# A change to a kernel

A Trainium2 kernel in raw Bass. Each change is traced through the code before it is run; then its result is given, and at the end why.

## The inputs

From the reference program:

~~~python
kernel_name = 'mk_decoder_postln_d2_seqx_r8_528cd2'
~~~

The reference program's inputs, by name, type and shape:

~~~text
x: float32 [16, 64, 128]
ctx_1024: float32 [16, 64, 128]
L0_attn_qkv_w: float32 [128, 384]
L0_attn_qkv_b: float32 [384]
L0_attn_out_w: float32 [128, 128]
L0_attn_out_b: float32 [128]
L0_attn_g_attn: float32 [128]
L0_attn_b_attn: float32 [128]
L0_attn_g1: float32 [128]
L0_attn_b1: float32 [128]
L0_attn_g2: float32 [128]
L0_attn_b2: float32 [128]
L0_attn_w_ctx: float32 [128, 128]
L0_attn_w_x: float32 [128, 128]
L0_attn_b_inl: float32 [128]
L0_attn_ff_w1: float32 [128, 512]
L0_attn_ff_b1: float32 [512]
L0_attn_ff_w2: float32 [512, 128]
L0_attn_ff_b2: float32 [128]
L0_xattn_Wq: float32 [128, 128]
L0_xattn_Wkv: float32 [128, 16]
L0_xattn_Wo: float32 [128, 128]
L0_ffn_w1: float32 [512, 128]
L0_ffn_conv_w: float32 [512, 1, 3]
L0_ffn_conv_b: float32 [512]
L0_ffn_w2: float32 [128, 512]
L1_attn_w_qkv: float32 [16, 3, 128, 64]
L1_attn_w_o: float32 [1024, 128]
L1_xattn_w_q: float32 [128, 128]
L1_xattn_w_k: float32 [128, 128]
L1_xattn_w_v: float32 [128, 128]
L1_xattn_w_o: float32 [128, 128]
L1_ffn_wq: float32 [128, 128]
L1_ffn_wk: float32 [128, 128]
L1_ffn_wv: float32 [128, 128]
L1_ffn_wo: float32 [128, 128]
L1_ffn_w_router: float32 [128, 8]
L1_ffn_wg: float32 [8, 128, 384]
L1_ffn_wu: float32 [8, 128, 384]
L1_ffn_wd: float32 [8, 384, 128]
L1_ffn_g1: float32 [128]
L1_ffn_g2: float32 [128]
~~~

## The kernel

This version passes the check below. Parts that the changes do not touch are left out, as marked.

~~~python
from contextlib import ExitStack, contextmanager
import numpy as np
import concourse.bass as bass
# ... lines 4 to 9 stand in the diff
AX = mybir.AxisListType.X
P = 128
B, S, D = 16, 64, 128
NTOK = B * S
NT = NTOK // P
HALF = NTOK // 2
TH = NT // 2
H, HD = 16, 8
FF = 512
NC = FF // P
NP1, N1 = 8, 64
NE, HID = 8, 384
HC = HID // P
NPAR = 14 + 2 * NC
ROUND = 1.5 * 2.0**23
# ... lines 25 to 28 left out
        self.current, self.past, self.stage = [], [], 0
    def sb(self, name, shape, dt=F32):
        self.buf[name] = self.stack.enter_context(self.nc.sbuf_tensor(name, [P, *shape], dt))
        return self.buf[name]
    def __getitem__(self, name):
        return self.buf[name]
def stage_semaphores(nc, ch, *names):
    sems = [nc.alloc_semaphore(f"{n}_{ch.stage}") for n in names]
    ch.current += sems
    return sems
@contextmanager
def stage_block(nc, ch):
    if ch.past:
        nc.clear_and_free_semaphores(ch.past)
    with nc.Block() as block:
        yield block
    ch.past, ch.current = ch.current, []
    ch.stage += 1
def tile_cols(t, n=P):
    return bass.ds(t * n, n)
def load_inputs(nc, ch, ins, cst):
    def line(v):
        return v.rearrange("(a n) -> a n", a=1)
# ... lines 52 to 178 stand in the diff
    with ExitStack() as st:
        stats_done, agg_done, var_done, root_done, normed, turned, stored = stage_semaphores(
            nc, ch, "stats_done", "agg_done", "var_done", "root_done", "normed", "turned", "stored")
        block = st.enter_context(stage_block(nc, ch))
        @block.vector
        def _(dve):
            for t in range(NT):
                dve.bn_stats(ch["stats"][:, t, :], src[:, t, :]).then_inc(stats_done, 1)
# ... lines 187 to 190 left out
            if rms:
                dve.tensor_tensor(var[:, :], mv[:, :, 0], mv[:, :, 0], ALU.mult).then_inc(var_done, 1)
                dve.wait_ge(var_done, 1)
                dve.scalar_tensor_tensor(out=var[:, :], in0=var[:, :], scalar=eps, in1=mv[:, :, 1], op0=ALU.add,
                                         op1=ALU.add).then_inc(var_done, 1)
# ... lines 196 to 206 left out
        def _(pool):
            pool.wait_ge(var_done, 2)
            pool.tensor_tensor(rstd[:, :], var[:, :], ch["minus_half"][:, :], ALU.pow).then_inc(root_done, 1)
        if featT is not None:
            @block.tensor
            def _(pe):
                for half in range(2):
                    for i in range(TH):
                        t = half * TH + i
                        pe.wait_ge(normed, t + 1)
                        mm = pe.transpose(psum[:, half, i * P:(i + 1) * P], dst[:, t, :], ch["identf"][:, :])
                    mm.then_inc(turned, 1)
            @block.scalar
            def _(act):
                for half in range(2):
                    act.wait_ge(turned, half + 1)
                    cols = featT[:, half * HALF:(half + 1) * HALF]
                    scale = par[:, gain:gain + 1] if gain is not None else 1.0
                    bias = par[:, shift:shift + 1] if shift is not None else 0.0
                    act.activation(cols, psum[:, half, :], ACT.Identity, scale=scale, bias=bias).then_inc(stored, 1)
                act.wait_ge(stored, 2)
        if out is not None:
            @block.sync
            def _(sp):
                rows = out.rearrange("(t b) s d -> (b s) t d", b=2)
                for half in range(2):
                    sp.wait_ge(normed, TH * (half + 1))
                    sp.dma_start(rows[:, half * TH:(half + 1) * TH, :], dst[:, half * TH:(half + 1) * TH, :])\
                        .then_inc(stored, 16)
                sp.wait_ge(stored, 32)
def small_qkv(nc, ch, wq, wk, wv, srcq, srckv, bias=False, rotated=None):
    psum, par = ch["psum"], ch["params"]
# ... lines 239 to 241 left out
    with ExitStack() as st:
        qk_done, qk_kept, v_done, v_kept, rot_done, rot_kept, mixed, mixed_k = stage_semaphores(
            nc, ch, "qk_done", "qk_kept", "v_done", "v_kept", "rot_done", "rot_kept", "mixed", "mixed_k")
        block = st.enter_context(stage_block(nc, ch))
# ... lines 246 to 256 left out
        def _(pe):
            four(pe, (wq, wk), qk_done)
            for half in range(2):
                for i in range(TH):
                    mm = pe.matmul(psum[:, 4 + half, i * P:(i + 1) * P], srckv[:, tile_cols(half * TH + i)], wv,
                                   start=True, stop=True)
                mm.then_inc(v_done, 1)
            if rotated is not None:
                four(pe, rotated, rot_done, qk_kept)
        @block.scalar
        def _(act):
            for n in range(4):
                act.wait_ge(qk_done, n + 1)
                act.activation(QK[n // 2][:, n % 2, :], psum[:, n, :], ACT.Identity,
                               bias=par[:, 10 + n:11 + n] if bias else 0.0).then_inc(qk_kept, 1)
# ... lines 272 to 278 left out
        def _(dve):
# ... lines 280 to 284 left out
                    dve.tensor_tensor(v, p, ch["rows"][:, 0, :].unsqueeze(1).to_broadcast([P, TH, D]), ALU.add)\
# ... lines 286 to 288 left out
            if rotated is not None:
                for n in range(4):
# ... lines 291 to 293 left out
                    dve.tensor_tensor(x, x, ch["cos"][:, :].unsqueeze(1).to_broadcast([P, NT, S]), ALU.mult)\
# ... lines 295 to 297 left out
                    dve.tensor_tensor(x, x, r, ALU.add).then_inc(mixed, 1)
                dve.wait_ge(mixed, 8)
            dve.wait_ge(v_kept, 2)
        if rotated is not None:
            @block.gpsimd
            def _(pool):
                for n in range(4):
                    r = ch["rot"][:, n, :].rearrange("p (t s) -> p t s", s=S)
# ... lines 306 to 312 stand in the diff
    pad, AT = ch["pad"], ch["AT"]
    with ExitStack() as st:
        (keys_spread, query_placed, scores_done, max_done, pad_max, centred, exp_done, pad_done, sum_done, sum_pad,
         inverse_done, probs_done, turned, turned_kept, values_placed, pv_done, out_kept) = stage_semaphores(
# ... lines 317 to 319 left out
        block = st.enter_context(stage_block(nc, ch))
        def rounds(eng, before, step):
            before()
            step(0, 0)
            with eng.Fori(0, NT // 2 - 2) as i:
                step(2 * i + 1, 1)
                step(2 * i + 2, 0)
            for t in range(NT - 3, NT):
# ... lines 328 to 333 stand in the diff
                pool.wait_ge(scores_done, t + 1)
                k = ch["KP"][:, :, tile_cols(t, S)]
                pool.tensor_tensor(Kx[:, s, :, :, :], k.unsqueeze(2).to_broadcast([P, 2, 8, S]),
                                   ch["head_of"][:, :].unsqueeze(1).unsqueeze(3).to_broadcast([P, 2, 8, S]),
                                   ALU.mult).then_inc(keys_spread, 1)
            def normalise(t, s):
                pool.wait_ge(inverse_done, t + 1)
                pool.wait_ge(turned, t + 1)
# ... lines 342 to 344 left out
            def before():
                pool.sem_inc(probs_done, 2)
# ... lines 347 to 355 left out
        def _(act):
            def place_query(t, s):
                act.wait_ge(scores_done, t + 1)
                for b in range(2):
                    rows = slice(64 * b, 64 * b + 64)
                    act.activation(Qd[rows, s, :, 64 * b:64 * b + 64], ch["QP"][rows, :, tile_cols(t, S)], ACT.Copy)\
                        .then_inc(query_placed, 1)
            def place_values(t, s):
                act.wait_ge(pv_done, t + 1)
                for b in range(2):
                    for odd in range(2):
                        src = ch["V"][64 * b:64 * b + 64, bass.ds(t, 1), :].rearrange(
                            "p a (g m o d) -> p (a g) m o d", g=4, m=2, o=2)[:, :, :, odd, :]
                        dst = Vd[64 * odd:64 * odd + 64, s, b, :, :].rearrange("p g (a d) -> p g a d", d=HD)
# ... lines 370 to 486 left out
def project_add(nc, ch, wo, dst, adds, featT=None, feat_bias=None):
    psum, AT = ch["psum"], ch["AT"]
# ... lines 489 to 491 left out
        block = st.enter_context(stage_block(nc, ch))
# ... lines 493 to 520 left out
            def _(act):
                for half in range(2):
                    act.wait_ge(feat_done, half + 1)
                    act.activation(featT[:, half * HALF:(half + 1) * HALF], psum[:, 2 + half, :], ACT.Identity,
                                   bias=ch["params"][:, feat_bias:feat_bias + 1]).then_inc(feat_kept, 1)
                act.wait_ge(feat_kept, 2)
def inner_steps(nc, ch, steps=8, dt=0.1):
    psum, xs, ctx = ch["psum"], ch["XT"], ch["LT"]
# ... lines 529 to 535 left out
        block = st.enter_context(stage_block(nc, ch))
# ... lines 537 to 539 left out
        def _(pe):
            with pe.Fori(0, steps) as i:
                for h in range(2):
                    pe.wait_ge(tanh_done[h], i + 1)
                    pe.matmul(psum[:, h, :], ch["wctx"][:, :], half_of(ctx, h), start=True, stop=False)
                    pe.wait_ge(state_done[h], i + 1)
                    pe.matmul(psum[:, h, :], ch["wx"][:, :], half_of(xs, h), start=False, stop=True)\
                        .then_inc(pre_done[h], 1)
        @block.scalar
        def _(act):
            def parts(h, i):
                act.wait_ge(state_done[h], i + 1)
                act.wait_ge(drift_done[h], i + 1)
                act.activation(slowed[:, h, :], w[:, h, :], ACT.Copy, scale=1.0 - dt).then_inc(parts_done[h], 1)
                act.activation(pulled[:, h, :], half_of(xs, h), ACT.Copy, scale=dt * dt).then_inc(parts_done[h], 1)
# ... lines 555 to 596 left out
def turn_add(nc, ch, featT, dst, add):
    psum = ch["psum"]
    with ExitStack() as st:
        turned, added = stage_semaphores(nc, ch, "turned", "added")
        block = st.enter_context(stage_block(nc, ch))
        @block.tensor
        def _(pe):
            for half in range(2):
                for i in range(TH):
                    mm = pe.transpose(psum[:, half, i * P:(i + 1) * P], featT[:, tile_cols(half * TH + i)],
                                      ch["identf"][:, :])
                mm.then_inc(turned, 1)
        @block.vector
        def _(dve):
            for half in range(2):
                dve.wait_ge(turned, half + 1)
                cols = slice(half * TH, (half + 1) * TH)
                dve.tensor_tensor(dst[:, cols, :], psum[:, half, :].rearrange("p (t d) -> p t d", d=D),
                                  add[:, cols, :], ALU.add).then_inc(added, 1)
            dve.wait_ge(added, 2)
def gelu_mlp(nc, ch, x0, x2, dst):
    psum, XT = ch["psum"], ch["XT"]
    with ExitStack() as st:
# ... lines 620 to 654 stand in the diff
                cols = slice(half * TH, (half + 1) * TH)
# ... lines 656 to 661 stand in the diff
    dve.tensor_scalar(tmp, tmp, ROUND + 127.0, ROUND - 128.0, ALU.min, ALU.max).then_inc(chain, 1)
    dve.wait_ge(chain, at + 2)
    return dve.tensor_scalar(dst, tmp, -ROUND, None, ALU.add)
def quantized_ffn(nc, ch, x, dst):
    psum, identf, identb = ch["psum"], ch["identf"], ch["identb"]
    wT = ch["wternT"]
    w1T, w2T = wT[:, 0, :], wT[:, 1, :].rearrange("p (c d) -> p c d", d=D)
    with ExitStack() as st:
        def sb(n, shape, dt=F32):
            return st.enter_context(nc.sbuf_tensor(n, [P, *shape], dt))
# ... lines 672 to 677 left out
        (chain, x_quantized, x_turned, x_kept, rows_done, rows_kept, hid_done, grid_done, centre_done, conv_done,
         silu_done, h_turned, h_quantized, hq_turned, hq_kept, down_done, added) = stage_semaphores(
# ... lines 680 to 682 left out
        block = st.enter_context(stage_block(nc, ch))
# ... lines 684 to 691 left out
        def _(dve):
            n = 0
            def own(ins):
                nonlocal n
                ins.then_inc(chain, 1)
                n += 1
                dve.wait_ge(chain, n)
# ... lines 699 to 702 left out
            own(dve.tensor_scalar(back[:, 0, :], amax[:, 0, :], ch["wmean"][:, 0:1], 1.0 / 127.0, ALU.mult, ALU.mult))
# ... lines 704 to 733 left out
                own(dve.tensor_scalar(back[:, 1, t:t + 1], amax[:, 1, t:t + 1], ch["wmean"][:, 1:2], 1.0 / 127.0,
                                      ALU.mult, ALU.mult))
# ... lines 736 to 814 left out
def wide_attention(nc, ch, w_qkv, w_o, dst):
    psum, XT = ch["psum"], ch["XT"]
    Pr, PT, mx, den, rden = (ch[n] for n in ("Pr", "PT", "mx", "den", "rden"))
    with ExitStack() as st:
        def sb(n, shape):
            return st.enter_context(nc.sbuf_tensor(n, [P, *shape], F32))
        W, Wo = sb("W", [2, 3, 2, N1]), sb("Wo", [2, D])
        QK, Vp, ctx = sb("QK", [2, 2, NTOK]), sb("Vp", [2, 2, NT, N1]), sb("ctx", [2, NTOK])
        loaded = stage_semaphores(nc, ch, "loaded0", "loaded1")
# ... lines 824 to 830 left out
        block = st.enter_context(stage_block(nc, ch))
# ... lines 832 to 839 left out
        def _(sp):
            def load(j, s):
                sp.wait_ge(v_done, 2 * j + 2)
                for par in range(2):
                    h = 2 * j + par
                    sp.dma_start(W[:, s, :, par, :], w_qkv[bass.ds(h, 1)].rearrange("h a v n -> v (h a) n"))\
                        .then_inc(loaded[s], 16)
                sp.wait_ge(out_done, j + 1)
                sp.dma_start(Wo[:, s, :], w_o[bass.ds(j * P, P), :]).then_inc(loaded_out[s], 16)
            load(0, 0)
            load(1, 1)
            with sp.Fori(1, NP1 // 2) as i:
                load(2 * i, 0)
                load(2 * i + 1, 1)
# ... lines 854 to 969 left out
        def _(pool):
            def step(j, i, s, one, two):
                pool.wait_ge(inverse_done, j + 1)
                pool.tensor_tensor(Pr[:, s, :, :], Pr[:, s, :, :], rden[:, s, :].unsqueeze(2).to_broadcast([P, 16, S]),
                                   ALU.mult).then_inc(probs_done, 1)
            pairs(pool, lambda: None, step)
        @block.vector
        def _(dve):
# ... lines 978 to 987 left out
            def before():
                dve.sem_inc(centred, 1)
                dve.sem_inc(ctx_kept, 4)
                dve.sem_inc(added, 2)
                centre(0, 0)
            def step(j, i, s, one, two):
                dve.wait_ge(exp_done, j + 1)
                dve.tensor_reduce(den[:, s, :], Pr[:, s, :, :], AX, ALU.add).then_inc(sum_done, 1)
                dve.wait_ge(sum_done, j + 1)
                dve.reciprocal(rden[:, s, :], den[:, s, :]).then_inc(inverse_done, 1)
                dve.wait_ge(pv_done, j + 3)
                dve.wait_ge(out_done, j + 1)
                for half in range(2):
                    dve.tensor_copy(ctx[:, s, half * HALF:(half + 1) * HALF], psum[:, half, :])\
                        .then_inc(ctx_kept, 1)
                if one:
                    centre(j + 1, 1 - s)
                dve.wait_ge(out_done, j + 3)
                for half in range(2):
                    rows = dst[:, half * TH:(half + 1) * TH, :]
                    dve.wait_ge(added, 2 * j + half + 1)
# ... lines 1009 to 1071 stand in the diff
        def units(eng, step):
            with eng.Fori(0, NE // 2 - 1) as i:
                for k in range(4):
# ... lines 1075 to 1106 stand in the diff
                pe.wait_ge(added, 4 * u + 4)
                for i4 in range(TH):
                    for c in range(HC):
                        mm = pe.matmul(psum[:, 6 + k % 2, i4 * P:(i4 + 1) * P], prod[:, k % 2, c, tile_cols(i4)],
                                       Wd[:, s, c, :], start=(c == 0), stop=(c == HC - 1))
                mm.then_inc(down_done, 1)
            def step(u, i, k, ahead):
# ... lines 1114 to 1119 stand in the diff
        @block.scalar
        def _(act):
            def gate(u, k):
                for c in range(HC):
# ... lines 1124 to 1129 stand in the diff
        @block.vector
        def _(dve):
            def multiply(u, k):
                dve.wait_ge(down_done, u + 1)
                for c in range(HC):
                    dve.wait_ge(silu_done, 3 * u + c + 4)
                    dve.wait_ge(up_done, 3 * u + c + 1)
                    dve.tensor_tensor(prod[:, k % 2, c, :], psum[:, HC + c, :], sg[:, c, :], ALU.mult)\
                        .then_inc(prod_done, 1)
            def add(u, i, k):
# ... lines 1140 to 1142 left out
                for i4 in range(TH):
                    t = half * TH + i4
                    dve.scalar_tensor_tensor(out=dst[:, t, :], in0=psum[:, 6 + half, i4 * P:(i4 + 1) * P],
                                             scalar=comb[:, t, bass.ds(2 * i + k // 2, 1)], in1=dst[:, t, :],
                                             op0=ALU.mult, op1=ALU.add).then_inc(added, 1)
            def step(u, i, k, ahead):
                if ahead:
# ... lines 1150 to 1155 stand in the diff
def decoder(nc, ins, cst, out):
    with ExitStack() as stack:
        ch = Chip(nc, stack)
        ch.buf["psum"] = stack.enter_context(nc.psum_tensor("psum", [P, 8, 512], F32))
# ... lines 1160 to 1179 left out
        ch.sb("identf", [P])
        ch.sb("identb", [P], BF16)
        ch.sb("ones", [P])
        ch.sb("causal", [S], BF16)
        ch.sb("causalf", [S])
        ch.sb("head_of", [8])
        ch.sb("iota8", [NE])
        ch.sb("cos", [S])
        ch.sb("sin", [S])
        ch.sb("wqkv0", [3 * D])
# ... lines 1190 to 1195 stand in the diff
        ch.sb("bw1", [NC, D])
        ch.sb("bw2", [FF])
        ch.sb("wtern", [2, FF], BF16)
        ch.sb("wternT", [2, FF], BF16)
        ch.sb("convw", [NC, 3])
        ch.sb("absum", [2])
        ch.sb("wmean", [2])
        ch.sb("winv", [2])
        ch.sb("ywo", [4, D])
        ch.sb("yw", [4 * D])
        ch.sb("mrot", [2, D])
        ch.sb("wrout", [NE])
        ch.sb("comb", [NT, NE])
        ch.sb("rows", [3, D])
        ch.sb("prow", [P])
        ch.sb("params", [NPAR])
        X, R, A, XT, CT, LT = (ch[n] for n in ("X", "R", "A", "XT", "CT", "LT"))
        load_inputs(nc, ch, ins, cst)
# ... lines 1214 to 1220 stand in the diff
        turn_add(nc, ch, XT, A, A)
        norm(nc, ch, A, R, XT, gain=4, shift=5)
        gelu_mlp(nc, ch, X, A, R)
        norm(nc, ch, R, X, XT)
        small_qkv(nc, ch, ch["xwq"][:, :], ch["xwkr"][:, 0, :], ch["xwkr"][:, 1, :], XT, CT)
        small_attention(nc, ch, zero_keys=2 * S)
# ... lines 1227 to 1232 left out
        yw = ch["yw"]
# ... lines 1234 to 1236 left out
        norm(nc, ch, R, X)
        norm(nc, ch, X, R, XT, gain=8, eps=1e-6, rms=True)
        small_qkv(nc, ch, ch["mwq"][:, :], ch["mwk"][:, :], ch["mwv"][:, :], XT, XT,
                  rotated=(ch["mrot"][:, 0, :], ch["mrot"][:, 1, :]))
# ... lines 1241 to 1251 stand in the diff
        block = st.enter_context(stage_block(nc, ch))
        @block.vector
        def _(dve):
            dve.tensor_tensor(dst[:, :, :], dst[:, :, :], add[:, :, :], ALU.add).then_inc(added, 1)
            dve.wait_ge(added, 1)
def constants():
# ... lines 1258 to 1261 left out
    return {
# ... lines 1263 to 1265 left out
        "iota8": np.tile(np.arange(NE, dtype=np.float32), (P, 1)),
# ... lines 1267 to 1269 left out
def kernel(**inputs):
# ... lines 1271 to 1275 left out
    arrays, ins, cst = {}, {}, {}
# ... lines 1277 to 1286 left out
~~~

## The check

Each version is built for the chip and then run in the instruction-level simulator with its race detector on. The run must end, and the outputs must be finite and agree with the reference within bounds. A version can fail by a data race, a semaphore race, a deadlock, NaN or inf, wrong values, a read of memory that it has not written, or a refusal by the build. The simulator fills memory that was never written with NaN and refuses most reads of bytes that still belong to an earlier tile.

## Change 1, to the kernel above

~~~diff
--- before.py
+++ after.py
@@ -4,6 +4,7 @@
 from concourse import mybir
 F32 = mybir.dt.float32
 BF16 = mybir.dt.bfloat16
+F32R = mybir.dt.float32r
 U32 = mybir.dt.uint32
 ALU = mybir.AluOpType
 ACT = mybir.ActivationFunctionType
@@ -52,127 +53,83 @@
     def row(v):
         return v.rearrange("(a n) -> a n", a=1).to_broadcast([P, v.shape[0]])
     prow = ch["prow"]
-    plain = [
+    first = [
         (ch["X"][:, :, :], ins["x"].rearrange("(t b) s d -> (b s) t d", b=2)),
         (ch["identf"][:, :], cst["identf"]),
-        (ch["A"][:, :, :], ins["ctx_1024"].rearrange("(t b) s d -> (b s) t d", b=2)),
+        (ch["wqkv0"][:, :], ins["L0_attn_qkv_w"]),
         (ch["causalf"][:, :], cst["causal"]), (ch["head_of"][:, :], cst["head_of"]),
-        (ch["cos"][:, :], cst["cos"]), (ch["sin"][:, :], cst["sin"]),
-        (ch["wqkv0"][:, :], ins["L0_attn_qkv_w"]), (ch["wo0"][:, :], ins["L0_attn_out_w"]),
+        (ch["rows"][:, 0, :], row(ins["L0_attn_qkv_b"][2 * D:3 * D])),
+    ]
+    for n, name in enumerate(["L0_attn_g_attn", "L0_attn_b_attn", "L0_attn_g1", "L0_attn_b1", "L0_attn_g2",
+                              "L0_attn_b2", "L0_attn_b_inl", "L0_attn_out_b", "L1_ffn_g1", "L1_ffn_g2"]):
+        first.append((prow[n:n + 1, :], line(ins[name])))
+    for n in range(4):
+        for b in range(2):
+            first.append((prow[10 + n:11 + n, 64 * b:64 * b + 64], line(ins["L0_attn_qkv_b"][64 * n:64 * n + 64])))
+    first.append((prow[14:14 + NC, :], ins["L0_attn_ff_b1"].rearrange("(c p) -> c p", p=P)))
+    first.append((prow[14 + NC:NPAR, :], ins["L0_ffn_conv_b"].rearrange("(c p) -> c p", p=P)))
+    later = [
+        (ch["wo0"][:, :], ins["L0_attn_out_w"]),
+        (ch["rows"][:, 1, :], row(ins["L0_attn_out_b"])),
         (ch["wctx"][:, :], ins["L0_attn_w_ctx"]), (ch["wx"][:, :], ins["L0_attn_w_x"]),
         (ch["ffw1"][:, :], ins["L0_attn_ff_w1"]),
         (ch["ffw2"][:, :, :], ins["L0_attn_ff_w2"].rearrange("(c p) d -> p c d", p=P)),
+        (ch["rows"][:, 2, :], row(ins["L0_attn_ff_b2"])),
+        (ch["C"][:, :, :], ins["ctx_1024"].rearrange("(t b) s d -> (b s) t d", b=2)),
         (ch["xwq"][:, :], ins["L0_xattn_Wq"]), (ch["xwkv"][:, :], ins["L0_xattn_Wkv"]),
         (ch["xwo"][:, :], ins["L0_xattn_Wo"]),
         (ch["bw1"][:, :, :], ins["L0_ffn_w1"].rearrange("(c p) d -> p c d", p=P)),
         (ch["bw2"][:, :], ins["L0_ffn_w2"]),
         (ch["convw"][:, :, :], ins["L0_ffn_conv_w"].rearrange("(c p) a k -> p c (a k)", p=P)),
+        (ch["cos"][:, :], cst["cos"]), (ch["sin"][:, :], cst["sin"]),
+        (ch["iota8"][:, :], cst["iota8"]),
         (ch["ywo"][:, 0, :], ins["L1_xattn_w_q"]), (ch["ywo"][:, 1, :], ins["L1_xattn_w_k"]),
         (ch["ywo"][:, 2, :], ins["L1_xattn_w_v"]), (ch["ywo"][:, 3, :], ins["L1_xattn_w_o"]),
         (ch["mwq"][:, :], ins["L1_ffn_wq"]), (ch["mwk"][:, :], ins["L1_ffn_wk"]),
         (ch["mwv"][:, :], ins["L1_ffn_wv"]), (ch["mwo"][:, :], ins["L1_ffn_wo"]),
         (ch["wrout"][:, :], ins["L1_ffn_w_router"]),
-        (ch["iota8"][:, :], cst["iota8"]),
-        (ch["rows"][:, 0, :], row(ins["L0_attn_qkv_b"][2 * D:3 * D])),
-        (ch["rows"][:, 1, :], row(ins["L0_attn_out_b"])),
-        (ch["rows"][:, 2, :], row(ins["L0_attn_ff_b2"])),
     ]
-    for n, name in enumerate(["L0_attn_g_attn", "L0_attn_b_attn", "L0_attn_g1", "L0_attn_b1", "L0_attn_g2",
-                              "L0_attn_b2", "L0_attn_b_inl", "L0_attn_out_b", "L1_ffn_g1", "L1_ffn_g2"]):
-        plain.append((prow[n:n + 1, :], line(ins[name])))
-    for n in range(4):
-        for b in range(2):
-            plain.append((prow[10 + n:11 + n, 64 * b:64 * b + 64], line(ins["L0_attn_qkv_b"][64 * n:64 * n + 64])))
-    plain.append((prow[14:14 + NC, :], ins["L0_attn_ff_b1"].rearrange("(c p) -> c p", p=P)))
-    plain.append((prow[14 + NC:NPAR, :], ins["L0_ffn_conv_b"].rearrange("(c p) -> c p", p=P)))
+    for e in range(2):
+        for n, name in enumerate(("L1_ffn_wg", "L1_ffn_wu")):
+            later.append((ch["We"][:, e, n * HID:(n + 1) * HID], ins[name][e]))
+        later.append((ch["Wd"][:, e, :, :], ins["L1_ffn_wd"][e].rearrange("(c p) d -> p c d", p=P)))
+    ch.arriving, ch.all_arrived = nc.alloc_semaphore("arriving"), 16 * len(later)
     with ExitStack() as st:
-        loaded, small_done, absum_done, total_done, scaled, ternary, turned, kept, ctx_turned, ones_set = stage_semaphores(
-            nc, ch, "loaded", "small_done", "absum_done", "total_done", "scaled", "ternary", "turned", "kept",
-            "ctx_turned", "ones_set")
+        loaded, small_done, ones_set, turned, kept = stage_semaphores(
+            nc, ch, "loaded", "small_done", "ones_set", "turned", "kept")
         psum = ch["psum"]
         block = st.enter_context(stage_block(nc, ch))
-        all_loaded = 16 * len(plain)
+        all_loaded = 16 * len(first)
         @block.sync
         def _(sp):
-            for dst, src in plain[0::2]:
+            for dst, src in first[0::2]:
                 sp.dma_start(dst, src).then_inc(loaded, 16)
+            for dst, src in later:
+                sp.dma_start(dst, src).then_inc(ch.arriving, 16)
         @block.gpsimd
         def _(pool):
             pool.memset(ch["minus_half"][:, :], -0.5).then_inc(small_done, 1)
             pool.memset(ch["Qd"][:, :, :, :], 0.0).then_inc(small_done, 1)
             pool.memset(ch["Vd"][:, :, :, :, :], 0.0).then_inc(small_done, 1)
-            pool.wait_ge(small_done, 3)
             pool.wait_ge(loaded, all_loaded)
-            for m in range(2):
-                pool.tensor_copy(ch["xwkr"][:, m, :].rearrange("p (h d) -> p h d", d=HD),
-                                 ch["xwkv"][:, m * HD:(m + 1) * HD].unsqueeze(1).to_broadcast([P, H, HD]))\
-                    .then_inc(small_done, 1)
-            for m, w in enumerate(("mwq", "mwk")):
-                src = ch[w][:, :].rearrange("p (h r d) -> p h r d", r=2, d=HD // 2)
-                dst = ch["mrot"][:, m, :].rearrange("p (h r d) -> p h r d", r=2, d=HD // 2)
-                pool.tensor_scalar(dst[:, :, 0, :], src[:, :, 1, :], -1.0, None, ALU.mult).then_inc(small_done, 1)
-                pool.tensor_copy(dst[:, :, 1, :], src[:, :, 0, :]).then_inc(small_done, 1)
-            pool.wait_ge(small_done, 9)
             pool.tensor_copy(ch["identb"][:, :], ch["identf"][:, :]).then_inc(small_done, 1)
             pool.tensor_copy(ch["causal"][:, :], ch["causalf"][:, :]).then_inc(small_done, 1)
-            pool.wait_ge(small_done, 11)
+            pool.wait_ge(small_done, 5)
         @block.scalar
         def _(act):
-            for dst, src in plain[1::2]:
+            for dst, src in first[1::2]:
                 act.dma_start(dst, src).then_inc(loaded, 16)
-            for half in range(2):
-                act.wait_ge(ctx_turned, half + 1)
-                act.activation(ch["CT"][:, half * HALF:(half + 1) * HALF], psum[:, half, :], ACT.Copy).then_inc(kept, 1)
-            act.wait_ge(ctx_turned, 3)
-            act.activation(ch["yw"][:, :], psum[:, 2, :], ACT.Copy).then_inc(kept, 1)
-            act.wait_ge(ctx_turned, 4)
+            act.wait_ge(turned, 1)
             act.activation(ch["params"][:, :], psum[:, 6, 0:NPAR], ACT.Copy).then_inc(kept, 1)
-            act.wait_ge(kept, 4)
+            act.wait_ge(kept, 1)
         @block.vector
         def _(dve):
             dve.memset(ch["ones"][:, :], 1.0).then_inc(ones_set, 1)
-            dve.wait_ge(loaded, all_loaded)
-            dve.tensor_reduce(ch["absum"][:, 0:1], ch["bw1"][:, :, :].rearrange("p c d -> p (c d)"), AX, ALU.add,
-                              apply_absolute_value=True).then_inc(absum_done, 1)
-            dve.tensor_reduce(ch["absum"][:, 1:2], ch["bw2"][:, :], AX, ALU.add,
-                              apply_absolute_value=True).then_inc(absum_done, 1)
-            dve.wait_ge(total_done, 1)
-            dve.tensor_scalar(ch["wmean"][:, :], psum[:, 3, 0:2], 1.0 / (FF * D), 1e-5, ALU.mult, ALU.max)\
-                .then_inc(scaled, 1)
-            dve.wait_ge(scaled, 1)
-            dve.reciprocal(ch["winv"][:, :], ch["wmean"][:, :]).then_inc(scaled, 1)
-            dve.wait_ge(scaled, 2)
-            for m, w in enumerate((ch["bw1"][:, :, :].rearrange("p c d -> p (c d)"), ch["bw2"][:, :])):
-                dve.tensor_scalar(w, w, ch["winv"][:, m:m + 1], ROUND, ALU.mult, ALU.add).then_inc(scaled, 1)
-                dve.wait_ge(scaled, 3 + 2 * m)
-                dve.tensor_scalar(w, w, -ROUND, 1.0, ALU.add, ALU.min).then_inc(scaled, 1)
-                dve.wait_ge(scaled, 4 + 2 * m)
-                dve.tensor_scalar(ch["wtern"][:, m, :], w, -1.0, None, ALU.max).then_inc(ternary, 1)
-            dve.wait_ge(turned, 1)
-            for m in range(2):
-                dve.tensor_copy(ch["wternT"][:, m, :], psum[:, 4 + m, 0:FF // 2].bitcast(BF16)).then_inc(ternary, 1)
-            dve.wait_ge(ternary, 4)
+            dve.wait_ge(ones_set, 1)
         @block.tensor
         def _(pe):
             pe.wait_ge(loaded, all_loaded)
-            for half in range(2):
-                for i in range(TH):
-                    mm = pe.transpose(psum[:, half, i * P:(i + 1) * P], ch["A"][:, half * TH + i, :], ch["identf"][:, :])
-                mm.then_inc(ctx_turned, 1)
-            for i in range(4):
-                mm = pe.transpose(psum[:, 2, i * P:(i + 1) * P], ch["ywo"][:, i, :], ch["identf"][:, :])
-            mm.then_inc(ctx_turned, 1)
-            pe.transpose(psum[:, 6, 0:NPAR], prow[0:NPAR, :], ch["identf"][0:NPAR, 0:NPAR]).then_inc(ctx_turned, 1)
-            pe.wait_ge(absum_done, 2)
-            pe.wait_ge(ones_set, 1)
-            pe.matmul(psum[:, 3, 0:2], ch["ones"][:, :], ch["absum"][:, :], start=True, stop=True).then_inc(total_done, 1)
-            pe.wait_ge(ternary, 2)
-            pe.wait_ge(small_done, 10)
-            for m in range(2):
-                for c in range(NC):
-                    mm = pe.transpose(psum[:, 4 + m, c * 64:(c + 1) * 64].bitcast(BF16),
-                                      ch["wtern"][:, m, c * P:(c + 1) * P], ch["identb"][:, :])
-            mm.then_inc(turned, 1)
+            pe.transpose(psum[:, 6, 0:NPAR], prow[0:NPAR, :], ch["identf"][0:NPAR, 0:NPAR]).then_inc(turned, 1)
 def norm(nc, ch, src, dst, featT=None, gain=None, shift=None, eps=1e-5, rms=False, out=None):
     psum, par = ch["psum"], ch["params"]
     mv, rstd, var = ch["mv"], ch["rstd"], ch["var"]
@@ -306,7 +263,7 @@
                     pool.wait_ge(rot_kept, n + 1)
                     pool.tensor_tensor(r, r, ch["sin"][:, :].unsqueeze(1).to_broadcast([P, NT, S]), ALU.mult)\
                         .then_inc(mixed_k, 1)
-def small_attention(nc, ch, causal=False, zero_keys=0):
+def small_attention(nc, ch, causal=False, zero_keys=0, arrivals=False):
     psum = ch["psum"]
     scale = float(HD) ** -0.5
     Qd, Kx, Vd, Pr, Pn, PT, mx, den, rden = (ch[n] for n in ("Qd", "Kx", "Vd", "Pr", "Pn", "PT", "mx", "den", "rden"))
@@ -328,6 +285,10 @@
                 step(t, t % 2)
         def has(t, ahead):
             return not isinstance(t, int) or 0 <= t + ahead < NT
+        if arrivals:
+            @block.sync
+            def _(sp):
+                sp.wait_ge(ch.arriving, ch.all_arrived)
         @block.gpsimd
         def _(pool):
             def spread_keys(t, s):
@@ -620,35 +581,90 @@
         hidden = st.enter_context(nc.sbuf_tensor("hidden", [P, NC, NTOK], F32))
         up_done, gelu_done, down_done, rest_done, added = stage_semaphores(
             nc, ch, "up_done", "gelu_done", "down_done", "rest_done", "added")
+        absum_done, total_done, scaled, ternary, ctx_turned, ctx_kept, yw_turned, ternary_turned, ready, w_high = \
+            stage_semaphores(nc, ch, "absum_done", "total_done", "scaled", "ternary", "ctx_turned", "ctx_kept",
+                             "yw_turned", "ternary_turned", "ready", "w_high")
         block = st.enter_context(stage_block(nc, ch))
         @block.tensor
         def _(pe):
-            for half in range(2):
+            def up(half):
                 for c in range(NC):
                     if half:
                         pe.wait_ge(gelu_done, c + 1)
                     pe.matmul(psum[:, c, :], ch["ffw1"][:, c * P:(c + 1) * P], XT[:, half * HALF:(half + 1) * HALF],
                               start=True, stop=True).then_inc(up_done, 1)
-            for half in range(2):
+            def down(half):
                 pe.wait_ge(gelu_done, NC * (half + 1))
                 for i in range(TH):
                     for c in range(NC):
                         mm = pe.matmul(psum[:, 4 + half, i * P:(i + 1) * P], hidden[:, c, tile_cols(half * TH + i)],
                                        ch["ffw2"][:, c, :], start=(c == 0), stop=(c == NC - 1))
                 mm.then_inc(down_done, 1)
+            up(0)
+            for half in range(2):
+                for i in range(TH):
+                    mm = pe.transpose(psum[:, 6 + half, i * P:(i + 1) * P], ch["C"][:, half * TH + i, :],
+                                      ch["identf"][:, :])
+                mm.then_inc(ctx_turned, 1)
+            pe.wait_ge(absum_done, 2)
+            pe.matmul(psum[:, 5, 0:2], ch["ones"][:, :], ch["absum"][:, :], start=True, stop=True).then_inc(total_done, 1)
+            up(1)
+            pe.wait_ge(ctx_kept, 1)
+            for i in range(4):
+                mm = pe.transpose(psum[:, 6, i * P:(i + 1) * P], ch["ywo"][:, i, :], ch["identf"][:, :])
+            mm.then_inc(yw_turned, 1)
+            down(0)
+            pe.wait_ge(ternary, 2)
+            pe.wait_ge(ctx_kept, 2)
+            for m in range(2):
+                for c in range(NC):
+                    at = m * FF // 2 + c * 64
+                    mm = pe.transpose(psum[:, 7, at:at + 64].bitcast(BF16), ch["wtern"][:, m, c * P:(c + 1) * P],
+                                      ch["identb"][:, :])
+            mm.then_inc(ternary_turned, 1)
+            pe.wait_ge(scaled, 1)
+            down(1)
         @block.scalar
         def _(act):
-            for n in range(2 * NC):
-                half, c = divmod(n, NC)
-                act.wait_ge(up_done, n + 1)
-                act.activation(hidden[:, c, half * HALF:(half + 1) * HALF], psum[:, c, :], ACT.Gelu,
-                               bias=ch["params"][:, 14 + c:15 + c]).then_inc(gelu_done, 1)
+            def gelu(half):
+                for c in range(NC):
+                    act.wait_ge(up_done, half * NC + c + 1)
+                    act.activation(hidden[:, c, half * HALF:(half + 1) * HALF], psum[:, c, :], ACT.Gelu,
+                                   bias=ch["params"][:, 14 + c:15 + c]).then_inc(gelu_done, 1)
+            gelu(0)
+            for half in range(2):
+                act.wait_ge(ctx_turned, half + 1)
+                act.activation(ch["CT"][:, half * HALF:(half + 1) * HALF], psum[:, 6 + half, :], ACT.Copy)\
+                    .then_inc(ctx_kept, 1)
+            gelu(1)
+            act.wait_ge(yw_turned, 1)
+            act.activation(ch["yw"][:, :], psum[:, 6, :], ACT.Copy).then_inc(ready, 1)
+            act.wait_ge(ternary_turned, 1)
+            act.activation(ch["wternT"][:, :, :].rearrange("p m f -> p (m f)"), psum[:, 7, :].bitcast(BF16), ACT.Copy)\
+                .then_inc(ready, 1)
+            act.wait_ge(ready, 2)
         @block.vector
         def _(dve):
+            w1, w2 = ch["bw1"][:, :, :].rearrange("p c d -> p (c d)"), ch["bw2"][:, :]
+            for m, w in enumerate((w1, w2)):
+                dve.tensor_reduce(ch["absum"][:, m:m + 1], w, AX, ALU.add, apply_absolute_value=True)\
+                    .then_inc(absum_done, 1)
             dve.tensor_tensor(dst[:, :, :], x0[:, :, :], x2[:, :, :], ALU.add).then_inc(rest_done, 1)
             dve.wait_ge(rest_done, 1)
             dve.tensor_tensor(dst[:, :, :], dst[:, :, :], ch["rows"][:, 2, :].unsqueeze(1).to_broadcast([P, NT, D]),
                               ALU.add).then_inc(rest_done, 1)
+            dve.wait_ge(total_done, 1)
+            dve.tensor_scalar(ch["wmean"][:, :], psum[:, 5, 0:2], 1.0 / (FF * D), 1e-5, ALU.mult, ALU.max)\
+                .then_inc(scaled, 1)
+            dve.wait_ge(scaled, 1)
+            dve.reciprocal(ch["winv"][:, :], ch["wmean"][:, :]).then_inc(scaled, 1)
+            dve.wait_ge(scaled, 2)
+            for m, w in enumerate((w1, w2)):
+                dve.tensor_scalar(w, w, ch["winv"][:, m:m + 1], ROUND, ALU.mult, ALU.add).then_inc(scaled, 1)
+                dve.wait_ge(scaled, 3 + 2 * m)
+                dve.tensor_scalar(w, w, -ROUND, 1.0, ALU.add, ALU.min).then_inc(scaled, 1)
+                dve.wait_ge(scaled, 4 + 2 * m)
+                dve.tensor_scalar(ch["wtern"][:, m, :], w, -1.0, None, ALU.max).then_inc(ternary, 1)
             dve.wait_ge(rest_done, 2)
             for half in range(2):
                 dve.wait_ge(down_done, half + 1)
@@ -656,6 +672,23 @@
                 dve.tensor_tensor(dst[:, cols, :], psum[:, 4 + half, :].rearrange("p (t d) -> p t d", d=D),
                                   dst[:, cols, :], ALU.add).then_inc(added, 1)
             dve.wait_ge(added, 2)
+        @block.gpsimd
+        def _(pool):
+            for m in range(2):
+                pool.tensor_copy(ch["xwkr"][:, m, :].rearrange("p (h d) -> p h d", d=HD),
+                                 ch["xwkv"][:, m * HD:(m + 1) * HD].unsqueeze(1).to_broadcast([P, H, HD]))\
+                    .then_inc(ready, 1)
+            for m, w in enumerate(("mwq", "mwk")):
+                src = ch[w][:, :].rearrange("p (h r d) -> p h r d", r=2, d=HD // 2)
+                turned = ch["mrot"][:, m, :].rearrange("p (h r d) -> p h r d", r=2, d=HD // 2)
+                pool.tensor_scalar(turned[:, :, 0, :], src[:, :, 1, :], -1.0, None, ALU.mult).then_inc(ready, 1)
+                pool.tensor_copy(turned[:, :, 1, :], src[:, :, 0, :]).then_inc(ready, 1)
+            for e in range(2):
+                pool.tensor_copy(ch["WH"][:, e, :], ch["We"][:, e, :]).then_inc(w_high, 1)
+                pool.wait_ge(w_high, e + 1)
+                pool.tensor_tensor(ch["WL"][:, e, :], ch["We"][:, e, :], ch["WH"][:, e, :].bitcast(F32), ALU.subtract)\
+                    .then_inc(ready, 1)
+            pool.wait_ge(ready, 10)
 def quantize(dve, chain, at, dst, src, tmp, scale, clipped=True):
     dve.tensor_scalar(tmp, src, scale, ROUND, ALU.mult, ALU.add).then_inc(chain, 1)
     dve.wait_ge(chain, at + 1)
@@ -1009,63 +1042,25 @@
                     dve.tensor_tensor(rows, psum[:, 6 + half, :].rearrange("p (t d) -> p t d", d=D), rows, ALU.add)\
                         .then_inc(added, 1)
             pairs(dve, before, step)
-def route(nc, ch):
-    psum, XT, iota = ch["psum"], ch["XT"], ch["iota8"]
+def split_product(pe, out, lhs, rhs, start=True, stop=True):
+    (lhs_high, lhs_low), (rhs_high, rhs_low) = lhs, rhs
+    pe.matmul(out, lhs_high, rhs_high, start=start, stop=False)
+    pe.matmul(out, lhs_high, rhs_low, start=False, stop=False)
+    return pe.matmul(out, lhs_low, rhs_high, start=False, stop=stop)
+def experts(nc, ch, wg, wu, wd, dst):
+    psum, XT, comb = ch["psum"], ch["XT"], ch["comb"]
+    W, Wd, WH, WL = ch["We"], ch["Wd"], ch["WH"], ch["WL"]
     with ExitStack() as st:
         def sb(n, shape, dt=F32):
-            return st.enter_context(nc.sbuf_tensor(n, [P, *shape], dt))
+            return st.enter_context(nc.sbuf_tensor(f"{n}_{ch.stage}", [P, *shape], dt))
+        XH, XL = sb("XH", [NTOK], F32R), sb("XL", [NTOK], F32R)
+        rows = (XH, XL)
+        sg, prod = sb("sg", [HC, HALF]), sb("prod", [2, HC, HALF])
         prob, top, at, atf = sb("prob", [NT, NE]), sb("top", [NT, 8]), sb("at", [NT, 8], U32), sb("atf", [NT, 8])
-        hi, total, pick = sb("hi", [NT]), sb("total", [NT]), sb("pick", [2, NT, NE])
+        hi, total, pick, iota = sb("hi", [NT]), sb("total", [NT]), sb("pick", [2, NT, NE]), ch["iota8"]
+        loaded = stage_semaphores(nc, ch, "loaded0", "loaded1")
         logits_done, chain, exp_done = stage_semaphores(nc, ch, "logits_done", "chain", "exp_done")
-        block = st.enter_context(stage_block(nc, ch))
-        @block.tensor
-        def _(pe):
-            for t in range(NT):
-                mm = pe.matmul(psum[:, 0, t * NE:(t + 1) * NE], XT[:, tile_cols(t)], ch["wrout"][:, :], start=True,
-                               stop=True)
-            mm.then_inc(logits_done, 1)
-        @block.scalar
-        def _(act):
-            act.wait_ge(chain, 2)
-            act.activation(prob[:, :, :], prob[:, :, :], ACT.Exp).then_inc(exp_done, 1)
-        @block.vector
-        def _(dve):
-            n = 0
-            def own(*ins):
-                nonlocal n
-                for x in ins:
-                    x.then_inc(chain, 1)
-                n += len(ins)
-                dve.wait_ge(chain, n)
-            def wide(a):
-                return a.unsqueeze(2).to_broadcast([P, NT, NE])
-            dve.wait_ge(logits_done, 1)
-            logits = psum[:, 0, 0:NT * NE].rearrange("p (t e) -> p t e", e=NE)
-            own(dve.tensor_reduce(hi[:, :], logits, AX, ALU.max))
-            own(dve.tensor_tensor(prob[:, :, :], logits, wide(hi[:, :]), ALU.subtract))
-            dve.wait_ge(exp_done, 1)
-            own(dve.tensor_reduce(total[:, :], prob[:, :, :], AX, ALU.add))
-            own(dve.reciprocal(total[:, :], total[:, :]))
-            own(dve.tensor_tensor(prob[:, :, :], prob[:, :, :], wide(total[:, :]), ALU.mult))
-            own(*[dve.max(top[:, t, :], prob[:, t, :]) for t in range(NT)])
-            own(*[dve.max_index(at[:, t, :], top[:, t, :], prob[:, t, :]) for t in range(NT)])
-            own(dve.tensor_copy(atf[:, :, :], at[:, :, :]))
-            own(dve.tensor_tensor(total[:, :], top[:, :, 0], top[:, :, 1], ALU.add))
-            own(dve.reciprocal(total[:, :], total[:, :]))
-            for k in range(2):
-                own(dve.tensor_tensor(pick[:, k, :, :], wide(atf[:, :, k]),
-                                      iota[:, :].unsqueeze(1).to_broadcast([P, NT, NE]), ALU.is_equal))
-                own(dve.tensor_tensor(pick[:, k, :, :], pick[:, k, :, :], wide(top[:, :, k]), ALU.mult))
-            own(dve.tensor_tensor(pick[:, 0, :, :], pick[:, 0, :, :], pick[:, 1, :, :], ALU.add))
-            own(dve.tensor_tensor(ch["comb"][:, :, :], pick[:, 0, :, :], wide(total[:, :]), ALU.mult))
-def experts(nc, ch, wg, wu, wd, dst):
-    psum, XT, comb = ch["psum"], ch["XT"], ch["comb"]
-    with ExitStack() as st:
-        def sb(n, shape):
-            return st.enter_context(nc.sbuf_tensor(n, [P, *shape], F32))
-        Wg, Wu, Wd = sb("Wg", [2, HID]), sb("Wu", [2, HID]), sb("Wd", [2, HC, D])
-        sg, prod = sb("sg", [HC, HALF]), sb("prod", [2, HC, HALF])
-        loaded = stage_semaphores(nc, ch, "loaded0", "loaded1")
+        w_high, w_low, x_high, x_low = stage_semaphores(nc, ch, "w_high", "w_low", "x_high", "x_low")
         gate_done, up_done, silu_done, prod_done, down_done, added = stage_semaphores(
             nc, ch, "gate_done", "up_done", "silu_done", "prod_done", "down_done", "added")
         block = st.enter_context(stage_block(nc, ch))
@@ -1075,32 +1070,46 @@
                     step(4 * i + k, i, k, True)
             for k in range(4):
                 step(2 * NE - 4 + k, NE // 2 - 1, k, k < 3)
+        def parts(high, low, *at):
+            return high[at], low[at]
         @block.sync
         def _(sp):
             def load(e, s):
-                sp.dma_start(Wg[:, s, :].unsqueeze(1), wg[bass.ds(e, 1)].rearrange("e d n -> d e n")).then_inc(loaded[s], 16)
-                sp.dma_start(Wu[:, s, :].unsqueeze(1), wu[bass.ds(e, 1)].rearrange("e d n -> d e n")).then_inc(loaded[s], 16)
+                for n, w in enumerate((wg, wu)):
+                    sp.dma_start(W[:, s, n * HID:(n + 1) * HID].unsqueeze(1),
+                                 w[bass.ds(e, 1)].rearrange("e d n -> d e n")).then_inc(loaded[s], 16)
                 sp.dma_start(Wd[:, s, :, :], wd[bass.ds(e, 1)].rearrange("e (c p) d -> p (e c) d", p=P))\
                     .then_inc(loaded[s], 16)
-            load(0, 0)
-            load(1, 1)
             with sp.Fori(1, NE // 2) as i:
                 for s in range(2):
                     sp.wait_ge(down_done, 4 * i + 2 * s)
                     load(2 * i + s, s)
+        @block.gpsimd
+        def _(pool):
+            def split(i, s):
+                pool.wait_ge(loaded[s], 48 * i)
+                pool.tensor_tensor(WH[:, s, :], W[:, s, :], ch["ones"][:, 0:1].to_broadcast([P, 2 * HID]), ALU.mult).then_inc(w_high, 1)
+                pool.wait_ge(w_high, 2 * i + s + 1)
+                pool.tensor_tensor(WL[:, s, :], W[:, s, :], WH[:, s, :].bitcast(F32), ALU.subtract).then_inc(w_low, 1)
+            pool.sem_inc(w_high, 2)
+            pool.sem_inc(w_low, 2)
+            with pool.Fori(1, NE // 2) as i:
+                split(i, 0)
+                split(i, 1)
         @block.tensor
         def _(pe):
             def up(u, i, k):
                 s, half = (k // 2) % 2, k % 2
-                pe.wait_ge(loaded[s], 48 * i + 48)
-                rhs = XT[:, half * HALF:(half + 1) * HALF]
+                pe.wait_ge(x_low, half + 1)
+                pe.wait_ge(w_low, 2 * i + s + 1)
+                rhs = parts(*rows, slice(None), slice(half * HALF, (half + 1) * HALF))
                 for c in range(HC):
+                    gate = parts(WH, WL, slice(None), s, slice(c * P, (c + 1) * P))
+                    lift = parts(WH, WL, slice(None), s, slice(HID + c * P, HID + (c + 1) * P))
                     pe.wait_ge(silu_done, 3 * u + c + 1)
-                    pe.matmul(psum[:, c, :], Wg[:, s, c * P:(c + 1) * P], rhs, start=True, stop=True)\
-                        .then_inc(gate_done, 1)
+                    split_product(pe, psum[:, c, :], gate, rhs).then_inc(gate_done, 1)
                     pe.wait_ge(prod_done, 3 * u + c + 1)
-                    pe.matmul(psum[:, HC + c, :], Wu[:, s, c * P:(c + 1) * P], rhs, start=True, stop=True)\
-                        .then_inc(up_done, 1)
+                    split_product(pe, psum[:, HC + c, :], lift, rhs).then_inc(up_done, 1)
             def down(u, k):
                 s = k // 2
                 pe.wait_ge(prod_done, 3 * u + 6)
@@ -1114,6 +1123,10 @@
                 if ahead:
                     up(u + 1, i + (k + 1) // 4, (k + 1) % 4)
                 down(u, k)
+            for t in range(NT):
+                mm = pe.matmul(psum[:, 7, t * NE:(t + 1) * NE], XT[:, tile_cols(t)], ch["wrout"][:, :], start=True,
+                               stop=True)
+            mm.then_inc(logits_done, 1)
             pe.sem_inc(down_done, 2)
             up(0, 0, 0)
             units(pe, step)
@@ -1124,6 +1137,11 @@
                     act.wait_ge(gate_done, 3 * u + c + 1)
                     act.wait_ge(prod_done, 3 * u + c + 1)
                     act.activation(sg[:, c, :], psum[:, c, :], ACT.Silu).then_inc(silu_done, 1)
+            for half in range(2):
+                cols = slice(half * HALF, (half + 1) * HALF)
+                act.activation(XH[:, cols], XT[:, cols], ACT.Copy).then_inc(x_high, 1)
+            act.wait_ge(chain, 2)
+            act.activation(prob[:, :, :], prob[:, :, :], ACT.Exp).then_inc(exp_done, 1)
             act.sem_inc(silu_done, 3)
             gate(0, 0)
             units(act, lambda u, i, k, ahead: gate(u + 1, (k + 1) % 4) if ahead else None)
@@ -1150,6 +1168,38 @@
                     multiply(u + 1, (k + 1) % 4)
                 add(u, i, k)
             dve.sem_inc(prod_done, 3)
+            for half in range(2):
+                cols = slice(half * HALF, (half + 1) * HALF)
+                dve.wait_ge(x_high, half + 1)
+                dve.tensor_tensor(XL[:, cols], XT[:, cols], XH[:, cols].bitcast(F32), ALU.subtract).then_inc(x_low, 1)
+            n = 0
+            def own(*ins):
+                nonlocal n
+                for x in ins:
+                    x.then_inc(chain, 1)
+                n += len(ins)
+                dve.wait_ge(chain, n)
+            def wide(a):
+                return a.unsqueeze(2).to_broadcast([P, NT, NE])
+            dve.wait_ge(logits_done, 1)
+            logits = psum[:, 7, 0:NT * NE].rearrange("p (t e) -> p t e", e=NE)
+            own(dve.tensor_reduce(hi[:, :], logits, AX, ALU.max))
+            own(dve.tensor_tensor(prob[:, :, :], logits, wide(hi[:, :]), ALU.subtract))
+            dve.wait_ge(exp_done, 1)
+            own(dve.tensor_reduce(total[:, :], prob[:, :, :], AX, ALU.add))
+            own(dve.reciprocal(total[:, :], total[:, :]))
+            own(dve.tensor_tensor(prob[:, :, :], prob[:, :, :], wide(total[:, :]), ALU.mult))
+            own(*[dve.max(top[:, t, :], prob[:, t, :]) for t in range(NT)])
+            own(*[dve.max_index(at[:, t, :], top[:, t, :], prob[:, t, :]) for t in range(NT)])
+            own(dve.tensor_copy(atf[:, :, :], at[:, :, :]))
+            own(dve.tensor_tensor(total[:, :], top[:, :, 0], top[:, :, 1], ALU.add))
+            own(dve.reciprocal(total[:, :], total[:, :]))
+            for k in range(2):
+                own(dve.tensor_tensor(pick[:, k, :, :], wide(atf[:, :, k]),
+                                      iota[:, :].unsqueeze(1).to_broadcast([P, NT, NE]), ALU.is_equal))
+                own(dve.tensor_tensor(pick[:, k, :, :], pick[:, k, :, :], wide(top[:, :, k]), ALU.mult))
+            own(dve.tensor_tensor(pick[:, 0, :, :], pick[:, 0, :, :], pick[:, 1, :, :], ALU.add))
+            own(dve.tensor_tensor(comb[:, :, :], pick[:, 0, :, :], wide(total[:, :]), ALU.mult))
             dve.sem_inc(added, 8)
             multiply(0, 0)
             units(dve, step)
@@ -1190,6 +1240,11 @@
         for name in ("wo0", "wctx", "wx", "xwq", "xwo", "mwq", "mwk", "mwv", "mwo"):
             ch.sb(name, [D])
         ch.sb("xwkv", [2 * HD])
+        ch.sb("C", [NT, D])
+        ch.sb("We", [2, 2 * HID])
+        ch.sb("Wd", [2, HC, D])
+        ch.sb("WH", [2, 2 * HID], F32R)
+        ch.sb("WL", [2, 2 * HID], F32R)
         ch.sb("xwkr", [2, D])
         ch.sb("ffw1", [FF])
         ch.sb("ffw2", [NC, D])
@@ -1214,7 +1269,7 @@
         w = ch["wqkv0"]
         norm(nc, ch, X, R, XT, gain=0, shift=1)
         small_qkv(nc, ch, w[:, 0:D], w[:, D:2 * D], w[:, 2 * D:3 * D], XT, XT, bias=True)
-        small_attention(nc, ch, causal=True)
+        small_attention(nc, ch, causal=True, arrivals=True)
         project_add(nc, ch, ch["wo0"][:, :], A, [X, ch["rows"][:, 1, :]], featT=LT, feat_bias=7)
         norm(nc, ch, A, R, XT, gain=2, shift=3)
         inner_steps(nc, ch)
@@ -1241,11 +1296,10 @@
         small_attention(nc, ch, causal=True)
         project_add(nc, ch, ch["mwo"][:, :], R, [X])
         norm(nc, ch, R, A, XT, gain=9, eps=1e-6, rms=True)
-        route(nc, ch)
         experts(nc, ch, ins["L1_ffn_wg"], ins["L1_ffn_wu"], ins["L1_ffn_wd"], R)
         sum_rows(nc, ch, R, X)
         norm(nc, ch, R, X, out=out)
-        nc.clear_and_free_semaphores(ch.past)
+        nc.clear_and_free_semaphores(ch.past + [ch.arriving])
 def sum_rows(nc, ch, dst, add):
     with ExitStack() as st:
         (added,) = stage_semaphores(nc, ch, "added")
~~~

### Trace

1. Hunks in order.
- `F32R` is added.
- `load_inputs` splits `plain` into `first` (semaphore `loaded`) and `later` (semaphore `ch.arriving`, queue sync). The ctx/yw turning, ternary weights, `xwkr` and `mrot` leave this block.
- `small_attention` gains a sync wait on `arriving`.
- `gelu_mlp` takes the removed work: banks 5 to 7, ten new semaphores, and a gpsimd block that also makes `WH`/`WL`.
- `route` merges into `experts`: logits in bank 7, F32R splits, and a pool `split`.
- `decoder` adds `C`, `We`, `Wd`, `WH`, `WL`, and clears `arriving` at the end.

2. `load_inputs` counts. Pool makes 3 memsets plus 2 copies, and `pool.wait_ge(small_done, 5)` matches. The copies wait for `loaded` at the full `16 * len(first)`. PE transposes `prow` after the same full count, and all `prow` rows are in `first`. `turned` reaches 1, `kept` reaches 1, and both waits ask for 1. Sync and scalar both add to `loaded`, but every wait asks for the grand total, so no subset can meet it.

3. Is any `later` buffer read before `sp.wait_ge(ch.arriving, ch.all_arrived)`? The first `norm` uses `X`, `identf`, `params` and `minus_half`. `small_qkv` uses `wqkv0` and `rows[:, 0, :]`, which is in `first`. Causal attention uses `causal` and `head_of`, both ready. `wo0` and `rows[:, 1, :]` are first read in `project_add`, a block later. `ctx_1024` now lands in `C`, so it does not share bytes with `A`. The wait takes the full total, which the Trainium skill's DMA page requires. `arriving` is not in any stage list, so no clear meets the late increments. This closes.

4. `gelu_mlp`, PE and PSUM. `up(0)` fills banks 0 to 3. The transposes fill 6 and 7, with `ctx_turned` going to 2. After `absum_done` 2, a matmul writes bank 5. `up(1)` waits `gelu_done` 1 to 4. `ywo` goes into bank 6 after `ctx_kept` 1, which is ACT's read of bank 6. `down(0)` uses bank 4. Ternary transposes go into bank 7 after `ctx_kept` 2. For m=1, c=3, `at` is 256+192=448 and ends at 512, so it stays within the bank. `down(1)` reuses bank 5 after `scaled` 1, the increment of the DVE read of it. No collision is found.

5. Can these engines block one another? ACT runs gelu(0), both ctx copies, gelu(1), then waits `yw_turned`. PE reaches that increment after `up(1)`, whose waits are met by gelu(0). DVE needs `total_done`, which PE gives once `absum_done` is 2, and DVE issues those reductions first. DVE makes `ternary` before it waits on `down_done`. `scaled` runs 1, 2, 3, 4, 5, 6, and its waits match. There is no cycle.

6. Now `ready`, quoted by engine. ACT: `act.activation(ch["yw"]...).then_inc(ready, 1)`, then the `wternT` copy with `.then_inc(ready, 1)`, then `act.wait_ge(ready, 2)`. Pool: two `xwkr` copies, four `mrot` operations and two `WL` subtractions each `.then_inc(ready, 1)`, which makes 8, then `pool.wait_ge(ready, 10)`. The total is 2 + 8 = 10, so the pool wait cannot be met early.

7. Can Pool meet the ACT wait? Pool has no wait on anything from ACT before its eight increments. Its inputs `xwkv`, `mwq`, `mwk` and `We` arrived blocks ago. Its first two `xwkr` copies can therefore raise `ready` to 2 while ACT is still in gelu(0). At the end, `act.wait_ge(ready, 2)` then passes although neither of ACT's own two copies need have completed. On another schedule, one ACT and one Pool increment, or both of ACT's, supply the 2. The value 2 is thus met by different increments from two engines with no order between them. That is a semaphore race.

8. Does anything else order those increments? `w_high` orders Pool with itself only. `ternary_turned` and `yw_turned` come from PE, whose waits are on ACT and DVE. No edge leads from Pool to ACT or back. The data itself is still protected, because `pool.wait_ge(ready, 10)` needs both ACT increments before Pool leaves the block. So the harm is not stale `wternT`. The ambiguous wait remains. Elsewhere in the printed kernel, unlike producers have separate counters (`mixed` for DVE, `mixed_k` for Pool), or a shared counter is awaited at its total.

9. `experts`, first trips. `w_low` starts at 2 by `sem_inc`, and unit 0 asks for 1. Expert 1 asks 2, expert 2 (i=1, s=0) asks 3, and expert 7 (i=3, s=1) asks 8. Pool gives 2+6=8. `split(1, 0)` waits `loaded[0]` at 48, which is three DMAs. The reload of slot 0 waits `down_done` 4, that is the initial 2 plus units 0 and 1, so PE has finished with `WH`, `WL` and `Wd` of slot 0. `Wd` is covered transitively: `loaded`, then `w_high`, then `w_low`, then PE.

10. Logits lie in bank 7. `down` first needs `added` 4, and `dve.sem_inc(added, 8)` follows the whole routing, so bank 7 has been read. `up(0, 0, 0)` waits `silu_done` 1, which ACT gives after the Exp. Exp needs `chain` 2, from DVE, after `logits_done`, which PE signals before `up`. This closes. `XH` is written by ACT and `XL` by DVE; PE waits `x_low` half+1, which follows `x_high`.

11. Operand types. Both matmul operands of `split_product` are F32R, written by engines into F32R tensors, and the subtractions read them as F32. The Trainium skill does not say more about that dtype's producers. Persistent SBUF grows by 25,600 bytes and `experts` adds `XH`/`XL`. The total cannot be formed, because the allocation list is left out.

12. Weighing. The arrival split, the banks and the expert pipeline hold in the printed lines. The one fault found is `act.wait_ge(ready, 2)` on a semaphore that Pool raises concurrently eight times. It is present on every schedule as an unordered pair of producers, and is met in the `gelu_mlp` block before `experts` runs. The forecast is a semaphore race reported there; the residual doubt is that the final count of 10 keeps the data right.

Verdict before the run: it fails with a semaphore race (chance of passing: 14 in 100).

### Result

The version failed with a semaphore race.

~~~text
SemaphoreRace: Activation (I-1459) waits for semaphore $125 ready_9 >= 2, which can be met by Pool (I-1445) (incremented it to 1), Pool (I-1446) (incremented it to 2) and also by Activation (I-1411) (incremented it to 9), Activation (I-1413) (incremented it to 10): on hardware the wait may pass after either.
~~~

## Trying a fix

Step 7 found it: `ready_9` ($125) is `ready`; Pool's I-1445 and I-1446 made it 1 and 2, Activation's I-1411 and I-1413 made it 9 and 10. ACT needs a private counter for its two copies; Pool then awaits its own eight. No other printed wait shows this slip.

~~~diff
--- before.py
+++ after.py
@@ -582,7 +582,7 @@
         up_done, gelu_done, down_done, rest_done, added = stage_semaphores(
             nc, ch, "up_done", "gelu_done", "down_done", "rest_done", "added")
-        absum_done, total_done, scaled, ternary, ctx_turned, ctx_kept, yw_turned, ternary_turned, ready, w_high = \
+        absum_done, total_done, scaled, ternary, ctx_turned, ctx_kept, yw_turned, ternary_turned, ready, w_high, kept = \
             stage_semaphores(nc, ch, "absum_done", "total_done", "scaled", "ternary", "ctx_turned", "ctx_kept",
-                             "yw_turned", "ternary_turned", "ready", "w_high")
+                             "yw_turned", "ternary_turned", "ready", "w_high", "kept")
         block = st.enter_context(stage_block(nc, ch))
         @block.tensor
@@ -639,9 +639,9 @@
             gelu(1)
             act.wait_ge(yw_turned, 1)
-            act.activation(ch["yw"][:, :], psum[:, 6, :], ACT.Copy).then_inc(ready, 1)
+            act.activation(ch["yw"][:, :], psum[:, 6, :], ACT.Copy).then_inc(kept, 1)
             act.wait_ge(ternary_turned, 1)
             act.activation(ch["wternT"][:, :, :].rearrange("p m f -> p (m f)"), psum[:, 7, :].bitcast(BF16), ACT.Copy)\
-                .then_inc(ready, 1)
-            act.wait_ge(ready, 2)
+                .then_inc(kept, 1)
+            act.wait_ge(kept, 2)
         @block.vector
         def _(dve):
@@ -689,5 +689,5 @@
                 pool.tensor_tensor(ch["WL"][:, e, :], ch["We"][:, e, :], ch["WH"][:, e, :].bitcast(F32), ALU.subtract)\
                     .then_inc(ready, 1)
-            pool.wait_ge(ready, 10)
+            pool.wait_ge(ready, 8)
 def quantize(dve, chain, at, dst, src, tmp, scale, clipped=True):
     dve.tensor_scalar(tmp, src, scale, ROUND, ALU.mult, ALU.add).then_inc(chain, 1)
~~~

Only ACT raises `kept`, twice, and only Pool raises `ready`, 2 + 4 + 2 = 8 times, so each final wait counts its whole set and both engines finish their writes before the block ends. The stage takes one more semaphore. The main risk is a fault hidden behind this one in `experts`: the F32R operands, the two ways `WH` is made, or the `w_low` and `loaded` counts, though step 9's arithmetic holds. A pass is more likely than not. Chance of passing: 76 in 100.

The patched version passed the check.

The run confirms that separate counters clear the race in simulation; the patched version was not run on a chip. The patch cures the fault and adds no wait between engines. "No other printed wait shows this slip" holds for the printed calls, but `norm` has it latent: ACT and sync both raise `stored`, awaited at 2 and 32. A call with both `featT` and `out` would need two counters, or both waits at the grand total of 34. Step 8's sentence that a shared counter elsewhere is awaited at its total overlooks those two waits.

## Why change 1 failed

Where every increment is 1, as here, an increment that a `wait_ge` did not count is safe only when ordered after the wait or after the increments it counted; the message states the ambiguity. Pool's increments of `ready` are ordered after neither `act.wait_ge(ready, 2)` nor ACT's own two increments. Before the change ACT's copies raised `kept` and Pool's work `small_done`, each by one engine.

The data was probably safe on a chip: `pool.wait_ge(ready, 10)` needed both ACT copies, if the end of `nc.Block()`, whose code is not printed, joins the engines. The failing version was not run on a chip.

The trace in hindsight. The forecast was right. Step 7 decided it, and step 6's count of 2 + 8 = 10 recounts correctly; the patched version's waits of 2 and 8 agree with it. Step 8's "The data itself is still protected" rests on a join at the end of the block that no printed line shows. Step 11 left F32R operands and SBUF space open. The patched version keeps both unchanged, which settles them for the build and simulator only. It also keeps the arrival split, the bank plan and the expert pipeline of steps 3, 4, 9 and 10. The trace named no second fault, and the run showed none.

To carry over. When work is moved into a block and given an existing semaphore, list every engine that increments it. If an engine waits for less than the grand total, check that unordered increments from another engine cannot supply that value.
